# A change to a kernel

A Trainium2 kernel in raw Bass. Each change is traced through the code before it is run; then its result is given, and at the end why.

## The inputs

From the reference program:

~~~python
kernel_name = 'mk_gnn_resnorm_d2_gnn_r32_b62c65'
~~~

The reference program's inputs, by name, type and shape:

~~~text
x: float32 [3125, 256]
src: int32 [50000]
dst: int32 [50000]
edge_type_16: int32 [50000]
edge_type_5: int32 [50000]
edge_weight1: float32 [50000, 1]
node_type_3: int32 [3125]
L0_gnn_Wk: float32 [3, 256, 256]
L0_gnn_Wq: float32 [3, 256, 256]
L0_gnn_Wv: float32 [3, 256, 256]
L0_gnn_Ratt: float32 [5, 8, 32, 32]
L0_gnn_Rmsg: float32 [5, 8, 32, 32]
L0_gnn_pri: float32 [5, 8]
L0_gnn_Wa: float32 [3, 256, 256]
L0_gnn_skip: float32 [3]
L1_gnn_weight: float32 [16, 256, 256]
L1_gnn_gate_weight: float32 [16, 256, 1]
~~~

## The kernel

This version passes the check below. Parts that the changes do not touch are left out, as marked.

~~~python
from contextlib import ExitStack
import concourse.bass as bass
from concourse import mybir
F32 = mybir.dt.float32
F32R = mybir.dt.float32r
I32 = mybir.dt.int32
ALU = mybir.AluOpType
ACT = mybir.ActivationFunctionType
AX = mybir.AxisListType
P = 128
C = 256
HALVES = C // P
H, D = 8, 32
NT, ET, RT = 3, 5, 16
N, E = 3125, 50000
NODES = 121
ROUNDS = -(-N // NODES)
# ... lines 18 to 25 left out
SUPER = 4
STEPS = -(-ROUNDS // SUPER)
TILES = STEPS * SUPER
# ... lines 29 to 33 left out
META = STEPS - 1
# ... lines 35 to 46 left out
class Round:
    def __init__(self, eng, i, par, again=False):
# ... lines 49 to 52 left out
        self.before = 2 * i + (par - 1)
        self.first = isinstance(i, int) and self.number == 0
        self.final = isinstance(i, int) and self.number == ROUNDS - 1
# ... lines 56 to 101 left out
def build(nc, x, nt_rows, rec, dst_lines, norm, dst_grid, Wk, Wq, Wv, Ratt, Rmsg, pri, Wa, skip, Wr, gate_w, out):
    ktab = nc.dram_tensor("kv_table", [ROUNDS * NODES * ET, 2 * C], F32).ap()
# ... lines 104 to 106 left out
    ktab_n = ktab.rearrange("(n r) c -> n (r c)", r=ET)
# ... lines 108 to 110 left out
    ctx = ExitStack()
    with ctx:
        def sb(name, shape, dt=F32, life=ctx):
            return life.enter_context(nc.sbuf_tensor(name, shape, dt))
        def sem(name):
            return ctx.enter_context(nc.semaphore(name))
        def sems(name, n):
            return [sem(f"{name}{k}") for k in range(n)]
        norms = sb("norms", [P, ROUNDS, U])
        dstl = sb("dstl", [P, ROUNDS, U])
        edge_mask = sb("edge_mask", [P, ROUNDS, 2, U])
        reach = sb("reach", [P, ROUNDS, 2, U])
        ends = sb("ends", [P, ROUNDS, 2])
        rows = sb("rows", [P, 2, ROUNDS, U], I32)
        starts = sb("starts", [1, ROUNDS], I32)
        fill = sb("fill", [1, ROUNDS])
        most = sb("most", [1, 1])
        overfull = sb("overfull", [1, 1], I32)
        ones = sb("ones", [P, 1])
        ident = sb("ident", [P, P])
        ident_r = sb("ident_r", [P, P], F32R)
        iota_n = sb("iota_n", [P, NODES])
        base = sb("base", [P, ROUNDS])
        nmask = sb("nmask", [P, TILES, NT])
        calpha = sb("calpha", [P, ROUNDS, NT])
        keep = sb("keep", [P, ROUNDS])
        alpha = sb("alpha", [P, NT])
        gw = sb("gw", [P, HALVES, RT])
        gw_r = sb("gw_r", [P, 2, HALVES, RT], F32R)
        eps = sb("eps", [P, 1])
        unused = sb("unused", [P, 1])
        idx = sb("idx", [P, 2, U], I32)
        st6 = sb("st6", [P, 6])
        mv = sb("mv", [P, 2])
        sd = sb("sd", [P, 1])
        rstd = sb("rstd", [P, 1])
        den = sb("den", [P, H])
        rden = sb("rden", [P, H])
        gsum = sb("gsum", [P, 2, H])
        eg = sb("eg", [P, RT])
        eg1 = sb("eg1", [P, RT])
        gate = sb("gate", [P, 2, RT])
        SN = SUPER * NODES
        with ExitStack() as t_life:
            def tsb(name, shape, dt=F32):
                return sb(name, shape, dt, t_life)
            w_r = tsb("w_r", [P, 2, 3, NT, HALVES, C], F32R)
            grid_i = tsb("grid_i", [P, COUNT_COLS], I32)
            x_all = tsb("x_all", [NODES, TILES + SUPER, C])
# ... lines 160 to 170 stand in the diff
            grid_o = tsb("grid_o", [P, COUNT_COLS])
            cnt = tsb("cnt", [P, ROUNDS])
# ... lines 173 to 181 stand in the diff
            xb = lsb("xb", [NODES, 2, C])
            x1 = lsb("x1", [NODES, 2, C])
            z = lsb("z", [NODES, C])
            kv = lsb("kv", [P, 2, U, ROW])
            with ExitStack() as m_life:
                def msb(name, shape, dt=F32):
                    return sb(name, shape, dt, m_life)
                wr_r = msb("wr_r", [P, 2, HALVES, RT, C], F32R)
                mstage = msb("mstage", [NODES, 2, RT // PARTS, C])
                wa = msb("wa", [P, NT, HALVES, C])
                onehot_r = msb("onehot_r", [P, 2, U, NODES], F32R)
                onehotT_r = msb("onehotT_r", [NODES, U, P], F32R)
                qb_r = msb("qb_r", [NODES, 2, 2, C], F32R)
                S = msb("S", [P, H, U])
                masks = msb("masks", [P, 2, H, U])
                m2 = masks
                FB = msb("FB", [P, 2, H, U])
                carry_room = msb("carry_room", [P, 4 * P])
                ends_in = carry_room[:H, 0:2 * P].rearrange("p (k n) -> p k n", k=2)
                carry = msb("carry", [H, 2, P + 1])
                hN = z
                hm = msb("hm", [NODES, NT, C])
                hmT = msb("hmT", [P, HALVES, NT, NODES])
                x1T_r = msb("x1T_r", [P, 2, 2, HALVES, NODES], F32R)
            onehot_w = lsb("onehot_w", [P, LB, U, NODES])
            mrows = kv[:, :, :, :].rearrange("p b u c -> p (b u c)")[:, 0:LB * U * C].rearrange(
                "p (b u c) -> p b u c", b=LB, u=U)
        wr = kv[:, 1, :, :].rearrange("p u c -> p (u c)")[:, 0:HALVES * RT * C].rearrange(
            "p (h r c) -> p h r c", h=HALVES, r=RT)
        g_rec_w = FB[:, :, :, :].rearrange("p k h u -> p (k h u)").bitcast(I32)[:, 0:U * FIELDS].rearrange(
            "p (u f) -> p u f", f=FIELDS)
        g_e = masks[:, 0, :, :]
        g_norm = masks[:, 0, 0, :]
        g_local = S[:, 0, :]
        g_acc = carry_room[:NODES, 0:C + H]
        g_lines = kv[:, :, :, :].rearrange("p b u c -> p (b u c)")
        RW = ROUND_EDGES
        g_val, g_mask, g_run = (g_lines[:H, k * (RW + 1):(k + 1) * (RW + 1)] for k in range(3))
        g_here, g_beside, g_score = (g_lines[:H, 3 * (RW + 1) + k * RW:3 * (RW + 1) + (k + 1) * RW] for k in range(3))
# ... lines 221 to 227 left out
        ld_grid, ld_x, ld_wa, ld_wr, ld_gw, ld_rel, ld_small, ld_rec = (sem(n) for n in (
            "ld_grid", "ld_x", "ld_wa", "ld_wr", "ld_gw", "ld_rel", "ld_small", "ld_rec"))
        ld_types = sem("ld_types")
        ld_x0, ld_w, w_high, w_low = sem("ld_x0"), sems("ld_w", 3), sem("w_high"), sem("w_low")
        rel_high, rel_low, wr_high, wr_low, gw_high, gw_low = (sem(n) for n in (
            "rel_high", "rel_low", "wr_high", "wr_low", "gw_high", "gw_low"))
# ... lines 234 to 238 left out
        cnt_summed, starts_ready, tables_over, mask_ready = (sem(n) for n in (
            "cnt_summed", "starts_ready", "tables_over", "mask_ready"))
        xm_ready, x_filled, x_high, x_low, t_filled, t_act, t_dve = (sem(n) for n in (
            "xm_ready", "x_filled", "x_high", "x_low", "t_filled", "t_act", "t_dve"))
        t_stored, q_stored = sems("t_stored", 2), sems("q_stored", 2)
# ... lines 244 to 277 left out
        class Plan:
            def __init__(self, tiles, last=False):
# ... lines 280 to 288 left out
                self.nth_on_dve = {k: n + 1 for n, k in enumerate(dve)}
# ... lines 290 to 299 left out
        TURNS = [(t, h) for t in range(NT) for h in range(HALVES)]
        NX = len(TURNS)
        LEFT = ROUNDS - (STEPS - 1) * SUPER
        full, final = Plan(SUPER), Plan(LEFT, last=True)
        NJ, NA, ND, JB = len(full.jobs), len(full.nth_on_act), len(full.nth_on_dve), 6
# ... lines 305 to 320 left out
        def table_part(eng, s, job, b):
            _, t, q = job
            st = tstage[:NODES, t % 2, :, :]
            eng.wait_ge(t_stored[t % 2], s * 32 + 16 * (t // 2))
# ... lines 325 to 330 left out
        def _(sp):
            for k in range(2):
                sp.sem_inc(t_stored[k], 32)
# ... lines 334 to 336 left out
            sp.dma_start(x_all[:, 0:SUPER, :], x_tiles[:, 0:SUPER, :]).then_inc(ld_x0, 16)
            for k, w in enumerate((Wk, Wv, Wq)):
                sp.dma_start(w_in[:, k, :, :, :], w.rearrange("t (h p) n -> p t h n", p=P)).then_inc(ld_w[k], 16)
            sp.dma_start(grid_i[:, :], dst_grid).then_inc(ld_grid, 16)
            sp.wait_ge(zeroed, 1)
            for k, r in enumerate((Ratt, Rmsg)):
                for h in range(H):
                    q = D * (h % 4)
                    sp.dma_start(rel[q:q + D, k, h // 4, :, q:q + D],
                                 r[:, h].rearrange("r d f -> d r f")).then_inc(ld_rel, 16)
            for h in range(H):
                q = D * (h % 4)
                sp.dma_start(pris[q:q + D, h // 4, :], pri[h:h + 1, :].to_broadcast([D, ET])).then_inc(ld_rel, 16)
            sp.dma_start(x_all[:, SUPER:TILES, :], x_tiles[:, SUPER:, :]).then_inc(ld_x, 16)
            def store_table(s, plan, t, to):
                sp.wait_ge(t_act, s * NA + plan.last_of_tile(plan.nth_on_act, t))
                sp.wait_ge(t_dve, s * ND + plan.last_of_tile(plan.nth_on_dve, t))
                sp.dma_start(to, tstage[:, t % 2, :, :].rearrange("p r c -> p (r c)")).then_inc(t_stored[t % 2], 16)
            def store_queries(s, plan, t, to):
                sp.wait_ge(t_act, s * NA + plan.query(plan.nth_on_act, t))
                sp.wait_ge(t_dve, s * ND + plan.query(plan.nth_on_dve, t))
                sp.dma_start(to, qstage_r[:, t, :, :].rearrange("p k c -> p (k c)").bitcast(F32)).then_inc(q_stored[t % 2], 16)
            def store_tables(s):
                def nodes(t):
                    return bass.ds(s * SN + (t - SUPER) * NODES, NODES)
                for t in range(SUPER):
# ... lines 363 to 366 left out
            with sp.Fori(1, STEPS) as s:
                store_tables(s)
            done = STEPS * SN - SN
            for t in range(LEFT):
                store_table(STEPS, final, t, ktab_n[done + t * NODES:done + (t + 1) * NODES, :])
            for t in range(LEFT):
                store_queries(STEPS, final, t, qtab[done + t * NODES:done + (t + 1) * NODES, :])
            for k in range(2):
                sp.wait_ge(q_stored[k], 16 * (ROUNDS // 2 + 2))
            sp.wait_ge(tables_over, 1)
# ... lines 377 to 391 left out
            def l0(r):
                if not r.final:
# ... lines 394 to 415 left out
            with general(sp):
# ... lines 417 to 444 left out
                for h in range(HALVES):
                    sp.dma_start(wr[:, h, :, :], Wr[:, h * P:(h + 1) * P, :].rearrange("r p n -> p r n")).then_inc(ld_wa, 16)
# ... lines 447 to 452 left out
                    store_x1(f)
                    store_messages(f)
                tiles(sp, tile0)
                sp.wait_ge(x1_stored, 2 * 16 * ROUNDS)
                def tile1(f):
                    sp.dma_start(xb[:NODES, f.par, :], x1tab[bass.ds(f.tile * NODES, NODES), :]).then_inc(l_x[f.par], 16)
                    with sp.Fori(0, WINDOWS) as w:
                        load_records(w)
                        sp.dma_start(g_norm, norm[window(w)].rearrange("(p u) -> p u", p=P)).then_inc(g_in, 16)
                        take(sp, g_next, 1)
                    last(f)
                tiles(sp, tile1)
                sp.wait_ge(l_out, 2 * 16 * ROUNDS)
        @block.gpsimd
        def _(pool):
            pool.memset(rel[:, :, :, :, :], 0.0).then_inc(zeroed, 1)
            pool.memset(ident[:, :], 0.0).then_inc(pool_step, 1)
            pool.memset(ones[:, :], 1.0)
            pool.memset(eps[:, :], EPS)
            pool.memset(cell[:, :, :, :], 0.0).then_inc(pool_step, 1)
            pool.iota(iota_n[:, :], pattern=[[1, NODES]], base=0, channel_multiplier=0,
                      allow_small_or_imprecise_dtypes=True)
            pool.iota(base[:, :], pattern=[[NODES, ROUNDS]], base=0, channel_multiplier=0,
                      allow_small_or_imprecise_dtypes=True)
            pool.wait_ge(pool_step, 2)
            pool.memset(cell[:, 0, :, 0:1], 2 * BIG)
            pool.memset(cell[:, 1, :, U - 1:U], 2 * BIG)
            pool.affine_select(out=ident[:, :], in_=ident[:, :], compare_op=ALU.not_equal, fill=1.0,
                               base=0, pattern=[[-1, P]], channel_multiplier=1).then_inc(const_ready, 1)
            pool.dma_start(skips[:, :], skip.rearrange("(a t) -> a t", a=1).to_broadcast([P, NT])).then_inc(ld_small, 16)
            pool.dma_start(gw[:, :, :], gate_w.rearrange("(h p) r -> p h r", p=P)).then_inc(ld_gw, 16)
            pool.wait_ge(starts_ready, 1)
            with pool.Fori(0, ROUNDS) as j:
                s = pool.value_load(starts[0:1, bass.ds(j, 1)], min_val=0, max_val=E)
                pool.dma_start(recs[:, bass.ds(j, 1), :, :].rearrange("p j u f -> p (j u f)"),
                             rec[bass.ds(s, ROUND_EDGES), :].rearrange("(p u) f -> p (u f)", p=P)).then_inc(ld_rec, 16)
                pool.dma_start(norms[:, bass.ds(j, 1), :].rearrange("p j u -> p (j u)"),
                             norm[bass.ds(s, ROUND_EDGES)].rearrange("(p u) -> p u", p=P)).then_inc(ld_rec, 16)
# ... lines 491 to 497 stand in the diff
                for par in range(2):
                    settle(pool, const_ready)
                    if isinstance(pair, int) and par == 1:
                        pool.wait_ge(wr_low, HALVES)
                    pool.wait_ge(idx_ready[par], pair)
                    for u in range(U):
                        pool.indirect_dma_start(kv[:, par, u, 0:2 * C], None, ktab,
                                                bass.IndirectOffsetOnAxis(ap=idx[:, par, u:u + 1], axis=0)
                                                ).then_inc(kv_landed[par][u // GU], 16)
            gather(1)
            with pool.Fori(2, ROUNDS // 2 + 1) as pair:
                gather(pair)
            for b in range(PARTS):
                pool.wait_ge(m_stored[b], 16 * (ROUNDS + 1))
            pool.wait_ge(agg_done, ROUNDS)
            def gather_messages(r):
                if r.refills:
                    pool.wait_ge(l_agg, r.again)
                for u in range(U):
                    pool.indirect_dma_start(mrows[:, r.q, u, :], None, mtab,
                                            bass.IndirectOffsetOnAxis(ap=rows[:, 1, r.number, u:u + 1], axis=0)
                                            ).then_inc(l_landed[r.q][u * 2 // U], 16)
            for n in range(2, ROUNDS + 2):
                gather_messages(Turn(pool, n // LB, n % LB))
            with general(pool):
                def gather_window(table, width, b=0):
                    for u in range(U):
                        pool.indirect_dma_start(kv[:, b, u, 0:width], None, table,
                                                bass.IndirectOffsetOnAxis(ap=idx[:, b, u:u + 1], axis=0)
                                                ).then_inc(g_rows, 16)
                def pass_on(gathers):
                    pool.wait_ge(g_rows, gathers * 16)
                    pool.dma_reset(range(g_rows.num, g_rows.num + 1))
                    pool.sem_clear(g_rows)
                    pool.sem_inc(g_landed, 1)
                with pool.Fori(0, WINDOWS):
                    take(pool, g_idx, 1)
                    gather_window(ktab, 2 * C)
# ... lines 536 to 543 left out
        def _(pe):
# ... lines 545 to 547 left out
            def turn_x(s, n):
# ... lines 549 to 553 left out
                for q in range(SUPER):
# ... lines 555 to 562 left out
            def table_step(s, plan=full, first=False):
                pe.wait_ge(x_high, s * NX)
                pe.wait_ge(x_low, s * NX)
                for k, job in enumerate(plan.jobs):
                    if k in plan.turns:
                        turn_x(s + 1, plan.turns[k])
                    b = bank[k % JB]
                    before, of, there = (s, plan, k - JB) if k >= JB else (s - 1, full, max(j for j in range(NJ) if j % JB == k))
                    if of.on_dve(there):
                        pe.wait_ge(t_dve, before * ND + of.nth_on_dve[there])
                    else:
                        pe.wait_ge(t_act, before * NA + of.nth_on_act[there])
                    if job[0] == "kvT":
                        _, kk, ho = job
                        if first and ho == 0:
                            weights(kk)
                        terms = [(w_r[:, a, kk, t, h, ho * P:(ho + 1) * P], xmT_r[:, c, t, h, 0:plan.width])
                                 for t in range(NT) for h in range(HALVES) for a, c in PASSES]
                        for n, (lhsT, rhs) in enumerate(terms):
                            last = mm(b[:, 0:plan.width], lhsT, rhs, start=(n == 0), stop=(n == len(terms) - 1))
                    elif job[0] == "q":
                        o = slice(job[1] * NODES, (job[1] + 1) * NODES)
                        if first and job[1] == 0:
                            weights(2)
                        terms = [(xmT_r[:, a, t, h, o], w_r[:, c, 2, t, h, :])
                                 for t in range(NT) for h in range(HALVES) for a, c in PASSES]
                        for n, (lhsT, rhs) in enumerate(terms):
                            last = mm(b[:NODES, 0:C], lhsT, rhs, start=(n == 0), stop=(n == len(terms) - 1))
                    else:
                        _, t, q = job
                        o = slice(t * NODES, (t + 1) * NODES)
                        if (t, q) == (0, 0):
# ... lines 595 to 597 left out
                            last_kv = plan.jobs.index(("kvT", 1, HALVES - 1))
                            pe.wait_ge(t_act, s * NA + plan.nth_on_act[last_kv])
                            pe.wait_ge(t_dve, s * ND + plan.nth_on_dve[last_kv])
# ... lines 601 to 615 left out
            pe.wait_ge(t_dve, 2 * ND)
            mm(bank[0][0:1, 0:ROUNDS], ones[:, :], cnt[:, :], start=True, stop=True).then_inc(cnt_summed, 1)
            pe.wait_ge(starts_ready, 1)
            with pe.Fori(2, STEPS) as s:
                table_step(s)
            table_step(STEPS, final)
            pe.wait_ge(tables_over, 1)
# ... lines 623 to 646 left out
            def turn_h(f, h):
# ... lines 648 to 651 left out
                for t in range(NT):
# ... lines 653 to 655 left out
            def project(f):
                for h in range(HALVES):
                    pe.wait_ge(hT_ready[h], f.done)
                for n, (h, t) in enumerate((h, t) for h in range(HALVES) for t in range(NT)):
                    last = mm(b_out[:NODES, 0:C], hmT[:, h, t, :], wa[:, t, h, :],
                              start=(n == 0), stop=(n == 2 * NT - 1))
# ... lines 662 to 676 left out
            def message(f, c):
                pe.wait_ge(m_evac[c % 2], f.nth(MB, c // 2 + MB))
                terms = [(h, a, w) for h in range(HALVES) for a, w in PASSES]
                for n, (h, a, w) in enumerate(terms):
                    last = mm(b_m[c % 2][:NODES, :], x1T_r[:, f.par, a, h, :], wr_r[:, w, h, 2 * c:2 * c + 2, :],
# ... lines 682 to 708 left out
            def l0(r):
# ... lines 710 to 714 left out
                n = None if r.final else r.next()
# ... lines 716 to 726 left out
                if r.first:
                    pe.wait_ge(wr_high, HALVES)
                    pe.wait_ge(wr_low, HALVES)
# ... lines 730 to 788 left out
            with general(pe):
# ... lines 790 to 796 left out
                pe.wait_ge(wr_high, 2 * HALVES)
                pe.wait_ge(wr_low, 2 * HALVES)
                def tile0(f):
                    sum_windows(lambda u: onehot_r[:, 0, u, :].bitcast(F32), slice(C, ROW))
                    for h in range(HALVES):
                        turn_h(f, h)
                    project(f)
                    turn_x1(f)
                    gates(f)
                    for c in range(CHUNKS):
                        message(f, c)
                tiles(pe, tile0)
                tiles(pe, lambda f: sum_windows(lambda u: onehot_w[:, 0, u, :], slice(0, C)))
        @block.scalar
        def _(act):
            a = nc.scalar.activation
            act.sem_inc(t_act, NA)
            for k in range(2):
                act.sem_inc(m_evac[k], MB)
            for b in range(PARTS):
                act.sem_inc(m_stored[b], 16)
            def keep_xT(s, n):
                t, h = TURNS[n]
                act.wait_ge(x_filled, (s - 1) * NX + (n + 1))
                a(xmT_r[:, 0, t, h, :], bank[6 + n % 2][:, 0:SN], ACT.Copy).then_inc(x_high, 1)
            def keep_weights(k):
                act.wait_ge(ld_w[k], 16)
                a(w_r[:, 0, k, :, :, :], w_in[:, k, :, :, :], ACT.Copy).then_inc(w_high, 1)
            keep_weights(0)
            for n in range(NX):
                keep_xT(1, n)
            for k in (1, 2):
                keep_weights(k)
            act.wait_ge(ld_small, 16)
            a(alpha[:, :], skips[:, :], ACT.Exp, scale=-1.0).then_inc(alpha_exp, 1)
            act.wait_ge(const_ready, 1)
            a(ident_r[:, :], ident[:, :], ACT.Copy).then_inc(ident_high, 1)
            act.wait_ge(ld_gw, 16)
            a(gw_r[:, 0, :, :], gw[:, :, :], ACT.Copy).then_inc(gw_high, 1)
            act.wait_ge(rel_ready, HALVES)
# ... lines 837 to 848 stand in the diff
                        o, i = kvT_r[:, 0, job[1], job[2], 0:plan.width], b[:, 0:plan.width]
                    elif job[0] == "q":
                        t = job[1]
                        act.wait_ge(q_stored[t % 2], s * 32)
                        o, i = qstage_r[:, t, 0, :], b[:NODES, 0:C]
                    else:
                        o, i = table_part(act, s, job, b)
                    a(o, i, ACT.Copy).then_inc(t_act, 1)
# ... lines 857 to 862 stand in the diff
                j = bass.ds(r.number, 1)
                a(masks[:, :, :, :], edge_mask[:, j, :, :].rearrange("p j k u -> p (j k) u").unsqueeze(2)
                  .broadcast_to([P, 2, H, U]), ACT.Copy)
                a(gsum[:, :, :], ends[:, j, :].rearrange("p j k -> p (j k)").unsqueeze(2)
                  .broadcast_to([P, 2, H]), ACT.Copy).then_inc(masks_ready, 1)
            def keep_onehotT(r, g):
                act.wait_ge(ohT_filled[g], r.done)
                a(onehotT_r[:, g * GU:(g + 1) * GU, :], b_ohT[:NODES, :].rearrange("p (a b) -> p a b", a=GU),
                  ACT.Copy).then_inc(ohT_ready[g], 1)
            def keep_hT(f, h):
                act.wait_ge(hT_filled[h], f.done)
                a(hmT[:, h, :, :], b_tmp[:, 0:NT * NODES].rearrange("p (t n) -> p t n", t=NT),
                  ACT.Copy).then_inc(hT_ready[h], 1)
            def residual(f):
                act.wait_ge(x_loaded[f.par], f.loads(1))
                wait(act, x1_ready, f.number)
                a(z[:, :], xb[:NODES, f.par, :], ACT.Copy,
                  scale=keep[:NODES, bass.ds(f.tile, 1)]).then_inc(xs_ready, 1)
            def deviation(f):
                act.wait_ge(mv_ready, f.done)
                a(sd[:NODES, :], mv[:NODES, 1:2], ACT.Sqrt, bias=eps[:NODES, :]).then_inc(sd_ready, 1)
                wait(act, table_in, f.number)
                a(unused[:, :], eps[:, :], ACT.Exp).then_inc(table_in, 1)
            def keep_x1T(f):
                act.wait_ge(x1T_filled, f.done)
                a(x1T_r[:, f.par, 0, :, :], b_x1T.rearrange("p (h n) -> p h n", h=HALVES),
                  ACT.Copy).then_inc(x1T_high, 1)
            def gate_exps(f):
                act.wait_ge(gate_psum, f.done)
                a(eg[:NODES, :], b_gate, ACT.Exp, scale=-1.0).then_inc(eg_ready, 1)
            def keep_message(f, c):
                b = c * PARTS // CHUNKS
                if c == 0:
                    act.wait_ge(gate_ready, f.done)
                if c % (CHUNKS // PARTS) == 0:
                    if b < 2:
                        act.wait_ge(m_stored[b + 2], f.stores_before() + 16)
                    else:
                        act.wait_ge(m_stored[b - 2], f.stores() + 16)
                act.wait_ge(m_filled[c % 2], f.nth(MB, c // 2 + 1))
                for k in range(2):
                    q = 2 * c + k
                    last = a(mstage[:, b % 2, q % (RT // PARTS), :], b_m[c % 2][:NODES, k * C:(k + 1) * C],
                             ACT.Copy, scale=gate[:NODES, f.par, q:q + 1])
                last.then_inc(m_evac[c % 2], 1)
            def keep_ends(r):
                act.wait_ge(ends_turned, r.done)
                a(ends_in, b_ends.rearrange("p (k n) -> p k n", k=2), ACT.Copy).then_inc(ends_kept, 1)
            def exps(r):
                act.wait_ge(d_ready, r.done)
                a(kv[:, r.par, :, 2 * C:ROW], S[:, :, :].rearrange("p h u -> p u h"), ACT.Exp).then_inc(ex_ready, 1)
            act.wait_ge(mask_ready, 1)
            def l0(r):
                f = None if r.first else r.last()
                def messages(*chunks):
                    if r.older:
                        for c in chunks:
                            keep_message(r.older, c)
                n = None if r.final else r.next()
                spread_masks(r)
                if f:
                    keep_hT(f, 0)
                messages(0)
                if f:
                    keep_hT(f, 1)
                    residual(f)
                keep_ends(r)
                messages(1)
                if f:
                    deviation(f)
                messages(2)
                messages(3)
                if n:
                    keep_onehotT(n, 0)
                exps(r)
                if n:
                    keep_onehotT(n, 1)
                messages(4)
                if f:
                    keep_x1T(f)
                messages(5)
                if n:
                    keep_onehotT(n, 2)
                if f:
                    gate_exps(f)
# ... lines 948 to 958 stand in the diff
            keep_hT(f, 0)
            keep_message(o, 1)
            keep_hT(f, 1)
            residual(f)
            keep_message(o, 2)
            keep_message(o, 3)
            deviation(f)
            keep_message(o, 4)
            keep_message(o, 5)
            keep_x1T(f)
            keep_message(o, 6)
            keep_message(o, 7)
            gate_exps(f)
            for c in range(CHUNKS):
                keep_message(f, c)
            def l1(f):
                act.wait_ge(l_mv, f.done)
                a(sd[:NODES, :], mv[:NODES, 1:2], ACT.Sqrt, bias=eps[:NODES, :]).then_inc(l_sd, 1)
            rounds(act, l1)
            with general(act):
                with act.Fori(0, WINDOWS):
                    take(act, g_less, 1)
                    a(g_score, g_score, ACT.Exp).then_inc(g_exp, 1)
                for h in range(HALVES):
                    act.wait_ge(ld_wa, 16 * (1 + HALVES))
                    a(wr_r[:, 0, h, :, :], wr[:, h, :, :], ACT.Copy).then_inc(wr_high, 1)
                def tile0(f):
                    for h in range(HALVES):
                        keep_hT(f, h)
                    residual(f)
                    deviation(f)
                    keep_x1T(f)
                    gate_exps(f)
                    for c in range(CHUNKS):
                        keep_message(f, c)
                tiles(act, tile0)
                tiles(act, l1)
        @block.vector
        def _(dve):
            v = nc.vector
            dve.sem_inc(t_dve, ND)
# ... lines 1000 to 1010 left out
            for t in range(NT):
                link(v.tensor_scalar(nmask[:NODES, 0:TILES, t], nt_i[:NODES, :], float(t), None, ALU.is_equal))
            def mix():
# ... lines 1014 to 1016 left out
                for t in range(NT):
# ... lines 1018 to 1020 left out
            def low_part(o, i, high):
                return v.tensor_tensor(o, i, high.bitcast(F32), ALU.subtract)
            def make_xm(s):
                for t in range(NT):
                    for q in range(SUPER):
                        j = bass.ds(s * SUPER + (q - SUPER), 1)
# ... lines 1027 to 1029 left out
            def keep_xT_low(s, n):
                t, h = TURNS[n]
                dve.wait_ge(x_high, (s - 1) * NX + (n + 1))
                low_part(xmT_r[:, 1, t, h, :], bank[6 + n % 2][:, 0:SN], xmT_r[:, 0, t, h, :]).then_inc(x_low, 1)
# ... lines 1034 to 1036 left out
            def weights_low(k):
                dve.wait_ge(w_high, k + 1)
                low_part(w_r[:, 1, k, :, :, :], w_in[:, k, :, :, :], w_r[:, 0, k, :, :, :]).then_inc(w_low, 1)
# ... lines 1040 to 1045 left out
            for h in range(HALVES):
                v.scalar_tensor_tensor(rel[:, 0, h, :, :], rel[:, 0, h, :, :], float(D) ** -0.5,
                                       pris[:, h, :].unsqueeze(2).broadcast_to([P, ET, P]),
                                       ALU.mult, ALU.mult).then_inc(rel_ready, 1)
            dve.wait_ge(gw_high, 1)
            low_part(gw_r[:, 1, :, :], gw[:, :, :], gw_r[:, 0, :, :]).then_inc(gw_low, 1)
            dve.wait_ge(rel_high, 1)
            low_part(rel_r[:, 1, :, :, :, :], rel[:, :, :, :, :], rel_r[:, 0, :, :, :, :]).then_inc(rel_low, 1)
# ... lines 1054 to 1059 left out
            def table_step(s, plan=full, left=()):
                left = list(left)
                if plan is full:
                    dve.wait_ge(x_filled, s * NX)
                    make_xm(s + 1)
                for k, job in enumerate(plan.jobs):
                    if k in plan.turns:
                        keep_xT_low(s + 1, plan.turns[k])
                    if not plan.on_dve(k):
# ... lines 1069 to 1072 left out
                    if job[0] == "tab":
                        dve.wait_ge(t_filled, s * NJ + (k + 1))
                        o, i = table_part(dve, s, job, b)
                        v.tensor_copy(o, i).then_inc(t_dve, 1)
                        continue
                    dve.wait_ge(t_act, s * NA + plan.nth_on_act[k])
                    if job[0] == "kvT":
                        parts, i = [kvT_r[:, part, job[1], job[2], 0:plan.width] for part in range(2)], b[:, 0:plan.width]
                    else:
                        parts, i = [qstage_r[:, job[1], part, :] for part in range(2)], b[:NODES, 0:C]
                    low_part(parts[1], i, parts[0]).then_inc(t_dve, 1)
            table_step(1, left=range(EARLY, ROUNDS))
            dve.wait_ge(cnt_summed, 1)
            v.tensor_copy(starts[:, :], bank[0][0:1, 0:ROUNDS]).then_inc(starts_ready, 1)
            dve.wait_ge(starts_ready, 1)
            v.tensor_scalar(fill[:, ROUNDS - 1:], starts[:, ROUNDS - 1:], -1.0, float(E), ALU.mult, ALU.add)
            v.tensor_tensor(fill[:, 0:ROUNDS - 1], starts[:, 1:], starts[:, 0:ROUNDS - 1], ALU.subtract).then_inc(fill_ready, 1)
            dve.wait_ge(fill_ready, 1)
            v.tensor_reduce(most[:, :], fill[:, :], AX.X, ALU.max).then_inc(fill_ready, 1)
            dve.wait_ge(fill_ready, 2)
            v.tensor_scalar(overfull[:, :], most[:, :], -float(ROUND_EDGES), 0.0, ALU.add, ALU.max).then_inc(overfull_ready, 1)
            with dve.Fori(2, META) as s:
                table_step(s)
            dve.wait_ge(ld_rec, 32 * ROUNDS)
            dve.wait_ge(const_ready, 1)
            field = lambda k: recs[:, :, :, k]
            link(v.tensor_tensor(dstl[:, :, :], field(3), base[:, :].unsqueeze(2).broadcast_to([P, ROUNDS, U]), ALU.subtract))
            for k in range(2):
                link(v.tensor_tensor(same[:, :, k, :], field(3), field(4 + k), ALU.is_equal))
                link(v.tensor_scalar(same[:, :, k, :], same[:, :, k, :], -1.0, BIG, ALU.add, ALU.mult))
            link(v.tensor_copy(edge_mask[:, :, :, :], same[:, :, :, :]))
            link(v.memset(edge_mask[:, :, 0, 0:1], -BIG))
            link(v.memset(edge_mask[:, :, 1, U - 1:U], -BIG))
            for k in range(2):
                link(v.tensor_copy(line[:, 0, :].rearrange("p (j u) -> p j u", u=U), same[:, :, k, :]))
                c = cell[:, k, :, :].rearrange("p j u -> p (j u)")
                if k == 0:
                    link(v.tensor_tensor_scan(line[:, 1, :], c, line[:, 0, :], 0.0, ALU.add, ALU.min))
                else:
                    link(v.tensor_tensor_scan(line[:, 1, ::-1], c[:, ::-1], line[:, 0, ::-1], 0.0, ALU.add, ALU.min))
                link(v.tensor_copy(reach[:, :, k, :], line[:, 1, :].rearrange("p (j u) -> p j u", u=U)))
            link(v.tensor_copy(ends[:, :, 0], reach[:, :, 0, U - 1]))
            link(v.tensor_copy(ends[:, :, 1], reach[:, :, 1, 0]))
            for k, types in enumerate((ET, RT)):
                link(v.scalar_tensor_tensor(rows[:, k, :, :], field(0), float(types), field(1 + k), ALU.mult, ALU.add))
# ... lines 1118 to 1123 stand in the diff
            dve.wait_ge(ident_high, 1)
            v.memset(den[:, :], 1.0).then_inc(tables_over, 1)
            def row_index(r):
                v.tensor_copy(idx[:, r.par, :], rows[:, 0, bass.ds(r.number, 1), :].rearrange("p j u -> p (j u)")
                              ).then_inc(idx_ready[r.par], 1)
            def make_onehot(r):
                d = dstl[:, bass.ds(r.number, 1), :].rearrange("p j u -> p (j u)").unsqueeze(2).broadcast_to([P, U, NODES])
                v.tensor_tensor(onehot_r[:, r.par, :, :], iota_n[:, :].unsqueeze(1).broadcast_to([P, U, NODES]), d,
                                ALU.is_equal).then_inc(oh_ready, 1)
            def score(r, g):
                dve.wait_ge(kv_landed[r.par][g], r.loads(GU))
                for pr in range(2 * g, 2 * g + 2):
                    dve.wait_ge(qe_ready[pr % 2], r.nth(QB, pr // 2 + 1))
                    k = kv[:, r.par, 2 * pr:2 * pr + 2, 0:C]
                    ins = v.tensor_tensor(k, k, b_qe[pr % 2][:, :].rearrange("p (a c) -> p a c", a=2), ALU.mult)
                    ins.then_inc(qe_used[pr % 2], 1)
                for k in range(2):
                    dve.wait_ge(qe_used[k], r.nth(QB, g + 1))
                for u in range(g * GU, g * GU + GU, 4):
                    v.tensor_reduce(S[:, :, u:u + 4].rearrange("p h u -> p u h"),
                                    kv[:, r.par, u:u + 4, 0:C].rearrange("p u (h d) -> p u h d", h=H),
                                    AX.X, ALU.add).then_inc(scored, 1)
            def normalise(f, sums=b_agg):
                if sums is b_agg:
                    dve.wait_ge(agg_done, f.done)
                v.tensor_scalar_max(den[:NODES, :], sums[:NODES, C:C + H], 0.5).then_inc(den_ready, 1)
                dve.wait_ge(den_ready, f.done)
                v.reciprocal(rden[:NODES, :], den[:NODES, :]).then_inc(rden_ready, 1)
                dve.wait_ge(rden_ready, f.done)
                v.tensor_tensor(hN[:NODES, :].rearrange("p (h d) -> p h d", h=H),
                                sums[:NODES, 0:C].rearrange("p (h d) -> p h d", h=H),
                                rden[:NODES, :].unsqueeze(2).broadcast_to([NODES, H, D]), ALU.mult).then_inc(hN_ready, 1)
                dve.wait_ge(hN_ready, f.done)
                wait(dve, hT_filled[HALVES - 1], f.number)
                for t in range(NT):
                    last = v.tensor_scalar(hm[:NODES, t, :], hN[:NODES, :], calpha[:NODES, bass.ds(f.tile, 1), t],
                                           None, ALU.mult)
                last.then_inc(hm_ready, 1)
            def stats(f):
# ... lines 1163 to 1177 left out
            def keep_x1T_low(f):
                dve.wait_ge(x1T_high, f.done)
                low_part(x1T_r[:, f.par, 1, :, :], b_x1T.rearrange("p (h n) -> p h n", h=HALVES),
# ... lines 1181 to 1204 left out
                dve.wait_ge(maxima_step, r.nth(3, 1))
                v.tensor_tensor(m2[:, :, :, :], m2[:, :, :, :], FB[:, :, :, :], ALU.max).then_inc(maxima_step, 1)
                dve.wait_ge(maxima_step, r.nth(3, 2))
                v.tensor_tensor(m2[:, 0, :, :], m2[:, 0, :, :], m2[:, 1, :, :], ALU.max).then_inc(maxima_step, 1)
                dve.wait_ge(maxima_step, r.nth(3, 3))
                v.tensor_tensor(S[:, :, :], S[:, :, :], m2[:, 0, :, :], ALU.subtract).then_inc(d_ready, 1)
            def weigh(r):
                dve.wait_ge(ex_ready, r.done)
                for g in range(G):
                    u = slice(g * GU, g * GU + GU)
                    w = kv[:, r.par, u, C:2 * C].rearrange("p u (h d) -> p u h d", h=H)
                    e = kv[:, r.par, u, 2 * C:ROW].unsqueeze(3).broadcast_to([P, GU, H, D])
                    v.tensor_tensor(w, w, e, ALU.mult).then_inc(weighted[g], 1)
            def l0(r):
                f = None if r.first else r.last()
                score(r, 0)
                if r.older:
                    make_gates(r.older)
                score(r, 1)
                if f:
                    normalise(f)
                    if not r.final:
                        row_index(r.next())
                score(r, 2)
                score(r, 3)
                softmax(r)
                if f:
                    stats(f)
                if not r.final:
                    make_onehot(r.next())
                softmax_across(r)
                if f:
                    norm_rows(f)
                softmax_less(r)
                weigh(r)
                if f:
                    keep_x1T_low(f)
            row_index(Round(dve, 0, 0))
# ... lines 1243 to 1251 stand in the diff
            normalise(f)
            stats(f)
            norm_rows(f)
            keep_x1T_low(f)
            make_gates(f)
            def finish(f, sums=None):
                wait(dve, l_y, f.number)
                if sums is None:
                    sums = b_l[f.q]
                    dve.wait_ge(l_agg, f.done)
                dve.wait_ge(l_x[f.par], f.loads(1))
                v.scalar_tensor_tensor(z[:NODES, :], sums[:NODES, 0:C], 0.0, xb[:NODES, f.par, :],
                                       ALU.max, ALU.add).then_inc(l_z, 1)
                dve.wait_ge(l_z, f.done)
                v.bn_stats(st6[:NODES, :], z[:NODES, :]).then_inc(l_st, 1)
                settle(dve, const_ready)
                dve.wait_ge(l_st, f.done)
                v.bn_aggr(mv[:NODES, :], st6[:NODES, :]).then_inc(l_mv, 1)
                dve.wait_ge(l_sd, f.done)
                v.reciprocal(rstd[:NODES, :], sd[:NODES, :]).then_inc(l_rstd, 1)
                dve.wait_ge(l_rstd, f.done)
                wait(dve, l_out, f.stores_before())
                v.tensor_scalar(x1[:NODES, f.par, :], z[:NODES, :], mv[:NODES, 0:1], rstd[:NODES, 0:1],
                                ALU.subtract, ALU.mult).then_inc(l_y, 1)
            def weigh_onehot(r):
                if r.refills:
                    dve.wait_ge(l_agg, r.again)
                j = bass.ds(r.number, 1)
                for u in range(U):
                    last = v.tensor_scalar(onehot_w[:, r.q, u, :], iota_n[:, :], dstl[:, j, u], norms[:, j, u],
                                           ALU.is_equal, ALU.mult)
                last.then_inc(l_oh, 1)
            def l1(r):
                if not (isinstance(r.i, int) and r.number + 2 >= ROUNDS):
                    weigh_onehot(r.ahead())
                finish(r)
            dve.wait_ge(x1_stored, 16 * ROUNDS)
            dve.wait_ge(m_filled[1], ROUNDS * MB)
# ... lines 1290 to 1292 left out
            with general(dve):
# ... lines 1294 to 1297 left out
                with dve.Fori(0, WINDOWS):
                    take(dve, g_in, 16)
                    v.scalar_tensor_tensor(idx[:, 0, :], f(0), float(ET), f(1), ALU.mult, ALU.add)
# ... lines 1301 to 1329 left out
                for h in range(HALVES):
                    dve.wait_ge(wr_high, HALVES + h + 1)
                    low_part(wr_r[:, 1, h, :, :], wr[:, h, :, :], wr_r[:, 0, h, :, :]).then_inc(wr_low, 1)
# ... lines 1333 to 1342 left out
                def tile0(r):
                    step_on(v.memset(g_acc, 0.0))
                    with dve.Fori(0, WINDOWS):
                        begin(r.tile, onehot_r, 1, ET)
# ... lines 1347 to 1414 left out
~~~

## The check

Each version is built for the chip and then run in the instruction-level simulator with its race detector on. The run must end, and the outputs must be finite and agree with the reference within bounds. A version can fail by a data race, a semaphore race, a deadlock, NaN or inf, wrong values, a read of memory that it has not written, or a refusal by the build. The simulator fills memory that was never written with NaN and refuses most reads of bytes that still belong to an earlier tile. The race detector takes semaphore waits and drains, with what follows from them, as order. Queue order serves between TensorE's matmuls and transposes, except in the row-tile case below; on another engine it does not order a compute instruction's write after an earlier compute instruction's read, whatever the distance. It also counts as data races, when nothing orders them, two engines on one PSUM bank and 32-partition quadrant, reads included; two matmuls from different row tiles of one tiling mode into one bank and quadrant; and two Pool instructions in which different Q7 cores both read or both write the same 16 partitions, the cores being counted from each operand's start partition. A wait on an engine's compute instruction covers its earlier compute instructions. Most reads of SBUF or PSUM bytes last written under another tensor's name are refused, padding included.

## Change 1, to the kernel above

~~~diff
--- before.py
+++ after.py
@@ -160,11 +160,6 @@
             rel_r = tsb("rel_r", [P, 2, 2, HALVES, ET, P], F32R)
             xm = tsb("xm", [NODES, NT, SUPER, C])
             kvT_r = tsb("kvT_r", [P, 2, 2, HALVES, SN], F32R)
-            with ExitStack() as first_life:
-                w_in = sb("w_in", [P, 3, NT, HALVES, C], F32, first_life)
-                rel = sb("rel", [P, 2, HALVES, ET, P], F32, first_life)
-            tstage = tsb("tstage", [NODES, 2, ET, 2 * C])
-            qstage_r = tsb("qstage_r", [NODES, SUPER, 2, C], F32R)
             recs = tsb("recs", [P, ROUNDS, U, FIELDS], I32)
             cell = tsb("cell", [P, 2, ROUNDS, U])
             grid_f = tsb("grid_f", [P, COUNT_COLS])
@@ -173,9 +168,14 @@
             pris = tsb("pris", [P, HALVES, ET])
             nt_i = tsb("nt_i", [P, TILES], I32)
             skips = tsb("skips", [P, NT])
-            xmT_r = tsb("xmT_r", [P, 2, NT, HALVES, SN], F32R)
             same = tsb("same", [P, ROUNDS, 2, U])
             line = tsb("line", [P, 2, ROUNDS * U])
+            with ExitStack() as first_life:
+                w_in = sb("w_in", [P, 3, NT, HALVES, C], F32, first_life)
+                rel = sb("rel", [P, 2, HALVES, ET, P], F32, first_life)
+            qstage_r = tsb("qstage_r", [NODES, SUPER, 2, C], F32R)
+            tstage = tsb("tstage", [NODES, 2, ET, 2 * C])
+            xmT_r = tsb("xmT_r", [P, 2, NT, HALVES, SN], F32R)
         with ExitStack() as l_life:
             def lsb(name, shape, dt=F32):
                 return sb(name, shape, dt, l_life)
@@ -491,7 +491,9 @@
             pool.wait_ge(xm_ready, STEPS)
             for h in range(HALVES):
                 pool.dma_start(wr[:, h, :, :], Wr[:, h * P:(h + 1) * P, :].rearrange("r p n -> p r n")).then_inc(ld_wr, 16)
-            pool.wait_ge(tables_over, 1)
+            for k in range(2):
+                pool.wait_ge(t_stored[k], 16 * (ROUNDS // 2 + 2))
+            pool.wait_ge(t_dve, STEPS * ND + len(final.nth_on_dve))
             pool.memset(carry[:, 0, 0:1], -BIG)
             pool.memset(carry[:, 1, P:P + 1], -BIG).then_inc(carry_ends, 1)
             def gather(pair):
@@ -837,12 +839,17 @@
             a(rel_r[:, 0, :, :, :, :], rel[:, :, :, :, :], ACT.Copy).then_inc(rel_high, 1)
             act.wait_ge(w_low, 3)
             act.wait_ge(rel_low, 1)
+            def keep_relations(h):
+                act.wait_ge(ld_wr, 16 * HALVES)
+                a(wr_r[:, 0, h, :, :], wr[:, h, :, :], ACT.Copy).then_inc(wr_high, 1)
             def table_step(s, plan=full):
                 for k, job in enumerate(plan.jobs):
                     if k in plan.turns:
                         keep_xT(s + 1, plan.turns[k])
                     if not plan.on_act(k):
                         continue
+                    if plan is final and job == ("q", 0):
+                        keep_relations(0)
                     act.wait_ge(t_filled, s * NJ + (k + 1))
                     b = bank[k % JB]
                     if job[0] == "kvT":
@@ -857,6 +864,7 @@
             with act.Fori(1, STEPS) as s:
                 table_step(s)
             table_step(STEPS, final)
+            keep_relations(1)
             act.wait_ge(tables_over, 1)
             def spread_masks(r):
                 wait(act, d_ready, r.number)
@@ -948,11 +956,8 @@
                 if n:
                     keep_onehotT(n, 3)
                 messages(6, 7)
-            act.wait_ge(ld_wr, 16 * HALVES)
             for g in range(G):
                 keep_onehotT(Round(act, 0, 0), g)
-                if g % 2 == 0:
-                    a(wr_r[:, 0, g // 2, :, :], wr[:, g // 2, :, :], ACT.Copy).then_inc(wr_high, 1)
             rounds(act, l0)
             o, f = Round(act, LAST, 0), Round(act, LAST, 1)
             keep_message(o, 0)
@@ -1118,6 +1123,9 @@
             with dve.Fori(META, STEPS) as s:
                 table_step(s)
             table_step(STEPS, final)
+            for h in range(HALVES):
+                dve.wait_ge(wr_high, h + 1)
+                low_part(wr_r[:, 1, h, :, :], wr[:, h, :, :], wr_r[:, 0, h, :, :]).then_inc(wr_low, 1)
             for k in range(2):
                 dve.wait_ge(t_stored[k], 16 * (ROUNDS // 2 + 2))
             dve.wait_ge(x_low, STEPS * NX)
@@ -1243,9 +1251,6 @@
             row_index(Round(dve, 0, 1))
             make_onehot(Round(dve, 0, 0))
             dve.wait_ge(carry_ends, 1)
-            for h in range(HALVES):
-                dve.wait_ge(wr_high, h + 1)
-                low_part(wr_r[:, 1, h, :, :], wr[:, h, :, :], wr_r[:, 0, h, :, :]).then_inc(wr_low, 1)
             rounds(dve, l0)
             f = Round(dve, LAST, 1)
             make_gates(Round(dve, LAST, 0))
~~~

### Trace

1. Hunks, in diff order.
 - Hunks 1 and 2: `w_in`, `rel`, `qstage_r`, `tstage` and `xmT_r` move to the end of the `t_life` stack, with `qstage_r` before `tstage`.
 - Hunk 3: the Pool queue replaces `tables_over` with waits on `t_stored[0..1]` and `t_dve` before the `carry` memsets.
 - Hunk 4: ACT gains `keep_relations(h)` (wait `ld_wr`, write `wr_r[:, 0, h]`, inc `wr_high`), called before job ("q", 0) of the final plan.
 - Hunk 5: `keep_relations(1)` follows the final step.
 - Hunk 6: the old ACT copies and their `ld_wr` wait go.
 - Hunk 7: DVE makes `wr_r[:, 1, h]` right after its final step.
 - Hunk 8: the old DVE copies, after `carry_ends`, go.

2. Constants. ROUNDS = 26, STEPS = 7, TILES = 28, LEFT = 2, SN = 484. `score` gives GU = 4, so U = 16 with G = 4. Fields 0 to 5 are used, so FIELDS is taken as 6. COUNT_COLS is left out and taken near 391. PARTS = 4 follows from `m_stored[b + 2]` and `m_stored[b - 2]`.

3. New `t_life` offsets, bytes per partition from the start of the scope:
 - `w_r` 0–36864, `grid_i` to 38428, `x_all` to 71200
 - `rel_r` to 91680, `xm` to 103968, `kvT_r` to 119456
 - `recs` to 129440, `cell` to 132768, the small tensors to 136236
 - `same` to 139584, `line` to 142912
 - `qstage_r` to 151104, `tstage` to 171584, `xmT_r` to 194816

 `w_in` + `rel` is 18432 + 10240 = 28672, equal to `qstage_r` + `tstage`. So `xmT_r` begins exactly where `rel` ends and is not over the first-life pair. The total does not grow.

4. `l_life` offsets: `xb`, `x1`, `z` to 5120; `kv` to 71680, with `wr` at 38400–71168. `wr_r` runs 71680–137216: high h0 to 88064, high h1 to 104448, low h0 to 120832, low h1 to 137216. Then `mstage` to 145408, `wa` to 151552, `onehot_r` to 167040, `onehotT_r` to 175232, `qb_r` to 179328, and `carry` at about 183936–184968.

5. First-life reuse: can `qstage_r` or `tstage` be written while `w_in` or `rel` is still read? ACT waits `act.wait_ge(w_low, 3)` and `act.wait_ge(rel_low, 1)` before its first `table_step`. DVE's first table write waits on `t_filled` behind the PE's kvT work, whose `last_kv` wait needs ACT past those lines. Closed.

6. `wr` source: its load lies over `x_all` and waits `xm_ready` at STEPS, so the last reads by `make_xm` are over. `keep_relations` waits `ld_wr` 32. The seventh `make_xm` runs during step 6, so ACT's wait in the final step does not depend on the final step. No cycle appears.

7. Pool's `carry` memset lies over `xmT_r`. Count of `t_dve`: ND initially, six full steps, then the final jobs, so 7·ND + len(final.nth_on_dve), as the new wait says. DVE finishes every q and kvT low part after `t_act`, and ACT took those after `t_filled`. Hence the PE's reads of `xmT_r` are complete. `t_stored`: 32 + 13·16 = 240 = 16·(13 + 2). Met.

8. Do the gathers lose order with `tables_over` gone? `gather(1)` waits `idx_ready`, which DVE raises in `row_index` after `tables_over`. The `kv` half 1 gathers also keep `wr_low` HALVES. Ordered.

9. DVE low halves cover most of `kvT_r`, `recs`, `cell`, the small tensors and part of `same`. DVE's own earlier reads are ordered through the loop `t_dve` → PE bank wait → `t_filled` → DVE. The PE's `kvT_r` reads by table jobs are behind `wr_high` or a q job's `t_act`, provided the q jobs come last. For h1, `wr_high` 2 follows ACT's last job.

10. `onehot_r` (151552 on) lies over `tstage`, and DVE waits `t_stored` before it. `qstage_r` ends at 151104, 448 bytes below, so DVE needs no `q_stored` wait. `wa` and `mstage` lie over `qstage_r`; SP waits `q_stored` before going on to its loads, and the first message depends on those. The swap of `qstage_r` and `tstage` is what makes this fit.

11. `keep_relations(0)` is the sharp one. It writes 71680–88064, which is `rel_r`, and table jobs read `rel_r` on the PE. Does ACT know they are over? It runs before `act.wait_ge(t_filled, s * NJ + (k + 1))` of ("q", 0), so its knowledge ends at its previous job. `jobs` and the split of table jobs are left out. Two conditions are needed: q jobs after all table jobs in the final plan, and the last table job on ACT, or otherwise waited for.

12. First condition. In a full plan, q jobs read `xmT_r`, which `keep_xT(s + 1, ...)` overwrites during the step, so the full plan's q jobs precede its turns. The final plan has its own `last=True`, and SP stores final tables before final queries, which agrees with q last. Second condition: ACT's `t_filled` count is in PE order, and the Trainium skill's tensor page says matmuls finish in program order. So a last table job on ACT covers them all; one on DVE would leave its `rel_r` read unordered with the copy. The printed lines do not settle the split.

13. `keep_relations(1)` covers the tail of `rel_r`, then `xm` and the head of `kvT_r`. It follows ACT's last q job, whose `t_filled` covers every PE read if q is last. DVE's reads of `kvT_r` high are ordered by the PE's `last_kv` wait. Increments of `wr_high` still total HALVES before the general branch, so `HALVES + h + 1` there holds.

14. Weighing: every moved buffer, count and removed wait closes on a printed line except the `rel_r` overlap at ("q", 0). If that fails, it is met first, as a data race between an ACT write and a PE read. The new layout and Pool's exact waits fit a final plan with q jobs last, and ACT's in-order `t_filled` count would then close the overlap if the last table job is ACT's. The forecast leans narrowly to a pass.

Verdict before the run: it passes the check (chance of passing: 56 in 100).

### Result

The version passed the check. It also gave the right result on a Trainium2 chip.

## Why change 1 passed

A near version failed with a data race:

~~~text
RaceCondition: Single-core race (core 0)
WRITE(wr_r) without proper synchronization with prior op READ(tstage) that updates t_stored0 to 240, but this WRITE only waited on t_stored0 >= 224. The prior op is SDMA packets on HWDGE queue of SP (qSPDynamicHW) engines 0,1,2,3,4,5,6,7,8,9,10 (#79 on engine 0).
Prior Instruction I-181 :  SP DMACopy wait:S[t_dve]>=147 out=[dt.float32@kv_table_set+7434240:[[2560, 121], [1, 2560]]] in=[dt.float32@tstage_set:[[5120, 121], [1, 2560]]] queue=qSPDynamicHW mode=Copy oob_is_err=True cce_op=AluOpType.bypass single_packet=False ant_dge_precooked=True  update:S[t_stored0]+=16
[cut]
~~~

From that version to this one:

~~~diff
--- before.py
+++ after.py
@@ -161,9 +161,4 @@
             xm = tsb("xm", [NODES, NT, SUPER, C])
             kvT_r = tsb("kvT_r", [P, 2, 2, HALVES, SN], F32R)
-            with ExitStack() as first_life:
-                w_in = sb("w_in", [P, 3, NT, HALVES, C], F32, first_life)
-                rel = sb("rel", [P, 2, HALVES, ET, P], F32, first_life)
-            tstage = tsb("tstage", [NODES, 2, ET, 2 * C])
-            qstage_r = tsb("qstage_r", [NODES, SUPER, 2, C], F32R)
             recs = tsb("recs", [P, ROUNDS, U, FIELDS], I32)
             cell = tsb("cell", [P, 2, ROUNDS, U])
@@ -174,7 +169,12 @@
             nt_i = tsb("nt_i", [P, TILES], I32)
             skips = tsb("skips", [P, NT])
-            xmT_r = tsb("xmT_r", [P, 2, NT, HALVES, SN], F32R)
             same = tsb("same", [P, ROUNDS, 2, U])
             line = tsb("line", [P, 2, ROUNDS * U])
+            with ExitStack() as first_life:
+                w_in = sb("w_in", [P, 3, NT, HALVES, C], F32, first_life)
+                rel = sb("rel", [P, 2, HALVES, ET, P], F32, first_life)
+            qstage_r = tsb("qstage_r", [NODES, SUPER, 2, C], F32R)
+            tstage = tsb("tstage", [NODES, 2, ET, 2 * C])
+            xmT_r = tsb("xmT_r", [P, 2, NT, HALVES, SN], F32R)
         with ExitStack() as l_life:
             def lsb(name, shape, dt=F32):
~~~

The easiest place to break is the early write of the low half of `wr_r`. DVE now runs `low_part(wr_r[:, 1, h, :, :], ...)` right after its final `table_step`, ahead of its own `dve.wait_ge(t_stored[k], 16 * (ROUNDS // 2 + 2))`. A DMA of SP may still be reading `tstage` then.

The near version shows it. There `tstage` followed `kvT_r`, at about 119452–139932 (taking the unprinted COUNT_COLS as 391), while the low halves of `wr_r` fill 104448–137216. The message names the pair: a write of `wr_r` against a read of `tstage` whose completion brings `t_stored0` to 240, with only 224 waited for. The numbers agree: `s * 32 + 16 * (t // 2)` at s = 7, t = 0 is 224, and all stores give 32 + 13·16 = 240. The writer's engine is not printed, but it follows: ACT's high halves end at 104448, below `tstage` whatever COUNT_COLS is, and only DVE writes the low halves.

The new order declares `qstage_r` and then `tstage` after `line`, so `tstage` lies at about 151008–171488 (taking the unprinted FIELDS as 6 as well), above the end of `wr_r` at 137216. `onehot_r`, which lies over most of it, is written after the `t_stored` wait.

The trace in hindsight. The forecast was right, on partial reasons. Steps 3 and 4 decided it: their offsets, recounted, put `tstage` above `wr_r`, and step 9's list of what the low halves cover omits it. The trace did not ask about the early low write against the last `tstage` store, and weighed `rel_r` as the main risk instead.

Step 14, "closes on a printed line except the `rel_r` overlap", is false: step 10's "the first message depends on those" rests on SP's loads, which are left out, and step 9's `kvT_r` order holds only "provided the q jobs come last", which no printed line shows. FIELDS and COUNT_COLS in step 2 are guesses, and step 12's job order is inferred and its split left open.

The pass shows no race was found at `keep_relations(0)` on `rel_r`, or at `mstage` and `wa` over `qstage_r`; it does not print which job order protects the first.

To carry over. When a write to a reused SBUF region is moved ahead of a DMA completion wait, compare its byte range with every buffer whose store is still in flight, and check the full semaphore count against the count the writer has waited for.
